# A change to a kernel

A Trainium2 kernel in Tile for eight cores. Each change is traced through the code before it is run; then its result is given, and at the end why.

## The reference

~~~python
import numpy as np
import jax
import jax.numpy as jnp
def _softmax(x, axis=-1):
    return jax.nn.softmax(x, axis=axis)
def _gelu(x):
    return jax.nn.gelu(x, approximate=True)
def _silu(x):
    return jax.nn.silu(x)
def _sigmoid(x):
    return jax.nn.sigmoid(x)
def _layernorm(x, axis=-1, eps=1e-05):
    m = jnp.mean(x, axis=axis, keepdims=True)
    v = jnp.var(x, axis=axis, keepdims=True)
    return (x - m) / jnp.sqrt(v + eps)
def _scatter_add(tgt, idx, src, axis=0):
    return tgt.at[idx].add(src)
def _segment_sum(src, seg, n):
    return jax.ops.segment_sum(src, seg, n)
kernel_name = 'mk_seq_preln_d1_jaxref_r8_93ebb0'
def setup_float32(seed: int=0):
    np.random.seed(seed)
    _w = jnp.asarray
    def _L0_attn_setup():
        import jax, jax.numpy as jnp
        import numpy as np
        from jax import lax
        N_EMBD = 128
        N_HEAD = 16
        HEAD_DIM = N_EMBD // N_HEAD
        EPS = 1e-06
        B, T = (4, 256)
        def _feature_map(x):
            return jax.nn.elu(x) + 1.0
        key = jax.random.key(0)
        ks = jax.random.split(key, 5)
        scale = 1.0 / np.sqrt(N_EMBD)
        return {'x': jax.random.normal(ks[0], (B, T, N_EMBD), jnp.float32), 'W_attn': jax.random.normal(ks[1], (N_EMBD, 3 * N_EMBD), jnp.float32) * scale, 'b_attn': jax.random.normal(ks[2], (3 * N_EMBD,), jnp.float32) * 0.01, 'W_proj': jax.random.normal(ks[3], (N_EMBD, N_EMBD), jnp.float32) * scale, 'b_proj': jax.random.normal(ks[4], (N_EMBD,), jnp.float32) * 0.01}
    _L0_attn_in = _L0_attn_setup()
    def _L0_ffn_setup():
        import jax, jax.numpy as jnp
        import numpy as np
        B, S, D = (4, 256, 128)
        EXP = 4
        H = EXP * D
        E = 8
        TOP_K = 2
        key = jax.random.key(0)
        ks = jax.random.split(key, 8)
        scale1 = 1.0 / np.sqrt(D)
        scale2 = 1.0 / np.sqrt(H)
        x = jax.random.normal(ks[0], (B, S, D), dtype=jnp.float32)
        W1 = jax.random.uniform(ks[1], (E, D, H), jnp.float32, -scale1, scale1)
        b1 = jax.random.uniform(ks[2], (E, H), jnp.float32, -scale1, scale1)
        W2 = jax.random.uniform(ks[3], (E, H, D), jnp.float32, -scale2, scale2)
        b2 = jax.random.uniform(ks[4], (E, D), jnp.float32, -scale2, scale2)
        Wr = jax.random.uniform(ks[5], (D, E), jnp.float32, -scale1, scale1)
        br = jax.random.uniform(ks[6], (E,), jnp.float32, -scale1, scale1)
        return {'input_emb': x, 'W1': W1, 'b1': b1, 'W2': W2, 'b2': b2, 'Wr': Wr, 'br': br}
    _L0_ffn_in = _L0_ffn_setup()
    _d = {'L0_attn_x': _L0_attn_in['x'], 'L0_attn_W_attn': _L0_attn_in['W_attn'], 'L0_attn_b_attn': _L0_attn_in['b_attn'], 'L0_attn_W_proj': _L0_attn_in['W_proj'], 'L0_attn_b_proj': _L0_attn_in['b_proj'], 'L0_ffn_W1': _L0_ffn_in['W1'], 'L0_ffn_b1': _L0_ffn_in['b1'], 'L0_ffn_W2': _L0_ffn_in['W2'], 'L0_ffn_b2': _L0_ffn_in['b2'], 'L0_ffn_Wr': _L0_ffn_in['Wr'], 'L0_ffn_br': _L0_ffn_in['br']}
    _x0 = _d['L0_attn_x']
    _d['L0_attn_x'] = jax.random.normal(jax.random.fold_in(jax.random.key(0), 1), (16, 256, 128), dtype=_x0.dtype)
    del _x0
    return _d
def reference_float32(L0_attn_x, L0_attn_W_attn, L0_attn_b_attn, L0_attn_W_proj, L0_attn_b_proj, L0_ffn_W1, L0_ffn_b1, L0_ffn_W2, L0_ffn_b2, L0_ffn_Wr, L0_ffn_br):
    def _L0_attn_ref(x, W_attn, b_attn, W_proj, b_proj):
        import jax, jax.numpy as jnp
        import numpy as np
        from jax import lax
        N_EMBD = 128
        N_HEAD = 16
        HEAD_DIM = N_EMBD // N_HEAD
        EPS = 1e-06
        B, T = (4, 256)
        def _feature_map(x):
            return jax.nn.elu(x) + 1.0
        Bb, Tt, C = x.shape
        qkv = x @ W_attn + b_attn
        q, k, v = jnp.split(qkv, 3, axis=-1)
        def to_heads(t):
            return t.reshape(Bb, Tt, N_HEAD, HEAD_DIM).transpose(1, 0, 2, 3)
        q = _feature_map(to_heads(q))
        k = _feature_map(to_heads(k))
        v = to_heads(v)
        def step(carry, inp):
            kv, ksum = carry
            qt, kt, vt = inp
            kv = kv + kt[..., :, None] * vt[..., None, :]
            ksum = ksum + kt
            num = jnp.einsum('bhi,bhij->bhj', qt, kv)
            den = jnp.einsum('bhi,bhi->bh', qt, ksum)[..., None] + EPS
            return ((kv, ksum), num / den)
        init = (jnp.zeros((Bb, N_HEAD, HEAD_DIM, HEAD_DIM), x.dtype), jnp.zeros((Bb, N_HEAD, HEAD_DIM), x.dtype))
        _, y = lax.scan(step, init, (q, k, v))
        y = y.transpose(1, 0, 2, 3).reshape(Bb, Tt, C)
        return y @ W_proj + b_proj
    def _L0_ffn_ref(input_emb, W1, b1, W2, b2, Wr, br):
        import jax, jax.numpy as jnp
        import numpy as np
        B, S, D = (4, 256, 128)
        EXP = 4
        H = EXP * D
        E = 8
        TOP_K = 2
        logits = jnp.einsum('bsd,de->bse', input_emb, Wr) + br
        route_w = jax.nn.softmax(logits, axis=-1)
        _, topk_idx = jax.lax.top_k(route_w, TOP_K)
        mask = jax.nn.one_hot(topk_idx, E, dtype=route_w.dtype).sum(-2)
        routed = route_w * mask
        routed = routed / routed.sum(axis=-1, keepdims=True)
        h = jax.nn.relu(jnp.einsum('bsd,edh->ebsh', input_emb, W1) + b1[:, None, None, :])
        expert_out = jnp.einsum('ebsh,ehd->ebsd', h, W2) + b2[:, None, None, :]
        return jnp.einsum('bse,ebsd->bsd', routed, expert_out)
    x = L0_attn_x
    x = x + _L0_attn_ref(_layernorm(x, axis=-1), L0_attn_W_attn, L0_attn_b_attn, L0_attn_W_proj, L0_attn_b_proj)
    x = x + _L0_ffn_ref(_layernorm(x, axis=-1), L0_ffn_W1, L0_ffn_b1, L0_ffn_W2, L0_ffn_b2, L0_ffn_Wr, L0_ffn_br)
    return x
_drawn_inputs = setup_float32
def setup_float32(seed=0):
    import zlib
    import numpy as np
    out = dict(_drawn_inputs(seed))
    spreads = {}
    factors = {'L0_attn_b_attn': 3.594, 'L0_attn_b_proj': 3.761, 'L0_ffn_b1': 3.826, 'L0_ffn_b2': 3.225}
    for name, (base, spread) in spreads.items():
        noise = np.random.default_rng([zlib.crc32(name.encode()), seed]).standard_normal(out[name].shape)
        drawn = base * np.exp(spread * noise) if base else spread * noise
        out[name] = jnp.asarray(drawn.astype(out[name].dtype))
    for name, factor in factors.items():
        out[name] = (out[name] * factor).astype(out[name].dtype)
    return out
def setup_inputs():
    return {k: jnp.asarray(v).astype(jnp.bfloat16) for k, v in setup_float32(0).items()}
def reference(**inputs):
    out = reference_float32(**{k: v.astype(jnp.float32) for k, v in inputs.items()})
    return jax.tree.map(lambda v: v.astype(jnp.bfloat16), out)
~~~

## The kernel

This version passes the check below.

~~~python
import ml_dtypes
import numpy as np
from concourse import bass, mybir
from concourse.libnrt import (
    CoreAddress,
    get_dma_mask_from_physical,
    logical_to_physical_core_id,
)
BF = mybir.dt.bfloat16
F32 = mybir.dt.float32
ACT = mybir.ActivationFunctionType
ALU = mybir.AluOpType
AX = mybir.AxisListType
RANKS = ("core_a", "core_b", "hbm")
C_ID, C_TRI, C_BLK, C_ONE, C_M64, C_RM = 0, 128, 256, 384, 512, 576
C_END = 580
def input_shard_spec():
    return {"L0_attn_x": (RANKS, None, None)}
def _consts():
    c = np.zeros((128, C_END), np.float32)
    p = np.arange(128)
    c[:, C_ID:C_ID + 128] = np.eye(128)
    c[:, C_TRI:C_TRI + 128] = p[:, None] <= p[None, :]
    c[:, C_BLK:C_BLK + 128] = (p[:, None] // 8) == (p[None, :] // 8)
    c[:, C_ONE:C_ONE + 128] = 1.0
    c[:, C_M64:C_M64 + 64] = (p[:, None] % 64) <= np.arange(64)[None, :]
    c[:, C_RM:C_RM + 4] = ((p[:, None] % 32) // 8) == np.arange(4)[None, :]
    return c.astype(ml_dtypes.bfloat16)
def kernel(tc, ins, outs):
    nc = tc.nc
    out = outs[0]
    x = ins["L0_attn_x"]
    PE, V, S, G = nc.tensor, nc.vector, nc.scalar, nc.gpsimd
    with (
        tc.tile_pool(name="w", bufs=1) as wp,
        tc.tile_pool(name="act", bufs=2) as ap,
        tc.tile_pool(name="hp", bufs=4) as hp,
        tc.tile_pool(name="psg", bufs=3, space=bass.MemoryType.PSUM) as psg,
        tc.tile_pool(name="pss", bufs=2, space=bass.MemoryType.PSUM) as pss,
        tc.tile_pool(name="psy", bufs=3, space=bass.MemoryType.PSUM) as psy,
    ):
        xs = [wp.tile([128, 2, 128], BF, name=f"xs{b}") for b in range(2)]
        cst = wp.tile([128, C_END], BF, name="cst")
        wat = wp.tile([128, 384], BF, name="wat")
        wpr = wp.tile([128, 128], BF, name="wpr")
        wr = wp.tile([128, 8], BF, name="wr")
        w1 = [wp.tile([128, 512], BF, name=f"w1_{e}") for e in range(8)]
        w2 = [wp.tile([128, 4, 128], BF, name=f"w2_{e}") for e in range(8)]
        brow = wp.tile([2, 384], BF, name="brow")
        bprow = wp.tile([1, 128], BF, name="bprow")
        brr = wp.tile([1, 8], BF, name="brr")
        b1r = wp.tile([32, 128], BF, name="b1r")
        b2r = wp.tile([8, 128], BF, name="b2r")
        b1t = wp.tile([128, 32], F32, name="b1t")
        eps5 = wp.tile([128, 1], F32, name="eps5")
        eps6 = wp.tile([128, 1], F32, name="eps6")
        neg1 = wp.tile([128, 1], F32, name="neg1")
        one2 = wp.tile([2, 256], BF, name="one2")
        every = wp.tile([128, 8, 4, 128], BF, name="every")
        res = [wp.tile([128, 2, 128], BF, name=f"res{b}") for b in range(2)]
        table = nc.inline_tensor(_consts(), name="own_consts")
        V.memset(eps5[:], 1e-5)
        V.memset(eps6[:], 1e-6)
        V.memset(neg1[:], -1.0)
        V.memset(one2[:], 1.0)
        V.memset(brow[:], 1.0)
        warm = ap.tile([128, 1], F32, name="warm")
        S.activation(warm[:], eps5[:], ACT.Ln, bias=eps5[:])
        for b in range(2):
            nc.sync.dma_start(out=xs[b][:], in_=x[b].rearrange("(n p) d -> p n d", p=128))
        nc.scalar.dma_start(out=cst[:], in_=table[:])
        nc.scalar.dma_start(out=wat[:], in_=ins["L0_attn_W_attn"][:, :])
        nc.gpsimd.dma_start(out=brow[0:1, :], in_=ins["L0_attn_b_attn"].rearrange("(o n) -> o n", o=1))
        nc.gpsimd.dma_start(out=bprow[:], in_=ins["L0_attn_b_proj"].rearrange("(o n) -> o n", o=1))
        nc.sync.dma_start(out=wpr[:], in_=ins["L0_attn_W_proj"][:, :])
        nc.gpsimd.dma_start(out=wr[:], in_=ins["L0_ffn_Wr"][:, :])
        nc.gpsimd.dma_start(out=brr[:], in_=ins["L0_ffn_br"].rearrange("(o n) -> o n", o=1))
        nc.gpsimd.dma_start(out=b1r[:], in_=ins["L0_ffn_b1"].rearrange("e (c p) -> (e c) p", p=128))
        nc.gpsimd.dma_start(out=b2r[:], in_=ins["L0_ffn_b2"][:, :])
        for e in range(8):
            nc.sync.dma_start(out=w1[e][:], in_=ins["L0_ffn_W1"][e])
            nc.sync.dma_start(out=w2[e][:], in_=ins["L0_ffn_W2"][e].rearrange("(c p) d -> p c d", p=128))
        G.memset(every[:], 0.0)
        ident = cst[:, C_ID:C_ID + 128]
        tri = cst[:, C_TRI:C_TRI + 128]
        blk = cst[:, C_BLK:C_BLK + 128]
        ones = cst[:, C_ONE:C_ONE + 128]
        m64 = cst[:, C_M64:C_M64 + 64]
        def layernorm(src, dst, b, tag):
            st = ap.tile([128, 2, 6], F32, name=f"st{tag}")
            mv = ap.tile([128, 2, 2], F32, name=f"mv{tag}")
            ln = ap.tile([128, 2], F32, name=f"ln{tag}")
            rs = ap.tile([128, 2], F32, name=f"rs{tag}")
            for n in range(2):
                V.bn_stats(out=st[:, n, :], in_=src[:, n, :])
                V.bn_aggr(out=mv[:, n, :], in_=st[:, n, :])
            S.activation(ln[:], mv[:, :, 1], ACT.Ln, bias=eps5[:])
            S.activation(rs[:], ln[:], ACT.Exp, scale=-0.5)
            for n in range(2):
                V.tensor_scalar(dst[:, n, :], src[:, n, :], mv[:, n, 0:1], rs[:, n:n + 1], ALU.subtract, ALU.mult)
        def transpose2(src, dst):
            tp = psg.tile([128, 256], BF, name="tp", tag="g")
            for n in range(2):
                PE.transpose(tp[:, n * 128:(n + 1) * 128], src[:, n, :], ident)
            S.activation(dst[:], tp[:], ACT.Copy)
        b1p = psg.tile([128, 32], BF, name="b1p", tag="g")
        PE.transpose(b1p[:], b1r[:], cst[0:32, C_ID:C_ID + 32])
        V.tensor_copy(b1t[:], b1p[:])
        state = {}
        def attention(b):
            xn = ap.tile([128, 2, 128], BF, name="xn")
            layernorm(xs[b], xn, b, "a")
            xt = ap.tile([128, 256], BF, name="xt")
            transpose2(xn, xt)
            def feature(ps, dst, shape, name):
                ex = ap.tile(shape, F32, name=name)
                S.activation(ex[:], ps, ACT.Exp, bias=neg1[:])
                V.scalar_tensor_tensor(dst, ex[:], 1.0, ps, ALU.min, ALU.max)
            qk = psg.tile([128, 512], F32, name="qk", tag="g")
            for j in range(2):
                o = qk[:, j * 256:(j + 1) * 256]
                PE.matmul(o, brow[:, j * 128:(j + 1) * 128], one2[:], start=True, stop=False)
                PE.matmul(o, wat[:, j * 128:(j + 1) * 128], xt[:], start=False, stop=True)
            qkf = ap.tile([128, 512], BF, name="qkf")
            feature(qk[:], qkf[:], [128, 512], "qke")
            qf, kf = qkf[:, 0:256], qkf[:, 256:512]
            kv = psg.tile([128, 2, 256], F32, name="kv", tag="g")
            for n in range(2):
                PE.matmul(kv[:, n, :], one2[:, 0:128], brow[:, 128:384], start=True, stop=False)
                PE.matmul(kv[:, n, :], xt[:, n * 128:(n + 1) * 128], wat[:, 128:384], start=False, stop=True)
            kt = ap.tile([128, 2, 128], BF, name="kt")
            feature(kv[:, :, 0:128], kt[:], [128, 2, 128], "kte")
            vt = ap.tile([128, 2, 128], BF, name="vt")
            vm = ap.tile([128, 2, 4, 128], BF, name="vm")
            G.memset(vm[:], 0.0)
            V.tensor_scalar(vt[:], kv[:, :, 128:256], 1.0, None, ALU.subtract)
            for n in range(2):
                src = kv[:, n, 128:256].rearrange("p (g r j) -> p r g j", g=4, r=4)
                for r in range(4):
                    dst = vm[:, n, r, :].rearrange("p (g r j) -> p r g j", g=4, r=4)
                    G.tensor_copy(dst[:, r], vt[:, n, :].rearrange("p (g r j) -> p r g j", g=4, r=4)[:, r])
            qm = ap.tile([128, 4, 256], BF, name="qm")
            for r in range(4):
                V.tensor_scalar(qm[:, r, :], qf, cst[:, C_RM + r:C_RM + r + 1], None, ALU.mult)
            sc = ap.tile([128, 4, 2, 4, 64], BF, name="sc")
            for g in range(4):
                ps = pss.tile([128, 512], F32, name="ps", tag="s")
                for n in range(2):
                    for c in range(2):
                        t0 = n * 128 + c * 64
                        PE.matmul(
                            ps[64 * c:64 * c + 64, n * 256:(n + 1) * 256],
                            kf[32 * g:32 * g + 32, t0:t0 + 64],
                            qm[32 * g:32 * g + 32, :, t0:t0 + 64],
                            start=True, stop=True, skip_group_check=True,
                            tile_position=(32 * g, 64 * c),
                        )
                V.tensor_tensor(
                    sc[:, g].rearrange("p n r t -> p (n r) t"),
                    ps[:].rearrange("p (a t) -> p a t", t=64),
                    m64.unsqueeze(1).broadcast_to([128, 8, 64]),
                    ALU.mult,
                )
            cd = psg.tile([128, 512], F32, name="cd", tag="g")
            cum, den = cd[:, 0:256], cd[:, 256:512]
            PE.matmul(cum[:, 0:128], kt[:, 0, :], tri, start=True, stop=True)
            PE.matmul(cum[:, 128:256], kt[:, 0, :], ones, start=True, stop=False)
            PE.matmul(cum[:, 128:256], kt[:, 1, :], tri, start=False, stop=True)
            qc = ap.tile([128, 256], BF, name="qc")
            V.tensor_tensor(qc[:], cum, qf, ALU.mult)
            PE.matmul(den, blk, qc[:], start=True, stop=True)
            dl = ap.tile([128, 256], F32, name="dl")
            rd = ap.tile([128, 256], F32, name="rd")
            S.activation(dl[:], den, ACT.Ln, bias=eps6[:])
            S.activation(rd[:], dl[:], ACT.Exp, scale=-1.0)
            sp = psg.tile([128, 3, 128], F32, name="sp", tag="g")
            PE.matmul(sp[:, 0, :], kt[0:64, 0, :], vt[0:64, 0, :], start=True, stop=True)
            PE.matmul(sp[:, 1, :], kt[:, 0, :], vt[:, 0, :], start=True, stop=True)
            PE.matmul(sp[:, 2, :], kt[:, 0, :], vt[:, 0, :], start=True, stop=False)
            PE.matmul(sp[:, 2, :], kt[0:64, 1, :], vt[0:64, 1, :], start=False, stop=True)
            stt = ap.tile([128, 3, 128], BF, name="stt")
            V.tensor_tensor(stt[:], sp[:], blk.unsqueeze(1).broadcast_to([128, 3, 128]), ALU.mult)
            yn = ap.tile([128, 256], BF, name="yn")
            ynv = yn[:].rearrange("p (n c t) -> p c n t", n=2, c=2)
            rdv = rd[:].rearrange("p (n c t) -> p c n t", n=2, c=2)
            for c in range(2):
                yp = psy.tile([128, 2, 64], F32, name="yp", tag="y")
                for n in range(2):
                    ch = 2 * n + c
                    if ch:
                        PE.matmul(yp[:, n, :], stt[:, ch - 1, :], qf[:, ch * 64:ch * 64 + 64],
                                  start=(n == (0 if c else 1)), stop=False, skip_group_check=True)
                for n in range(2):
                    ch = 2 * n + c
                    for g in range(4):
                        for r in range(4):
                            PE.matmul(
                                yp[32 * g:32 * g + 32, n, :],
                                vm[64 * c:64 * c + 64, n, r, 32 * g:32 * g + 32],
                                sc[64 * c:64 * c + 64, g, n, r, :],
                                start=False, stop=(r == 3), skip_group_check=True,
                                tile_position=(64 * c, 32 * g),
                            )
                V.tensor_tensor(ynv[:, c], yp[:], rdv[:, c], ALU.mult)
            xp = psg.tile([128, 2, 128], F32, name="xp", tag="g")
            for n in range(2):
                PE.matmul(xp[:, n, :], one2[0:1, 0:128], bprow[:], start=True, stop=False)
                PE.matmul(xp[:, n, :], ident, xs[b][:, n, :], start=False, stop=False)
                PE.matmul(xp[:, n, :], yn[:, n * 128:(n + 1) * 128], wpr[:], start=False, stop=True)
            x1 = ap.tile([128, 2, 128], F32, name="x1")
            V.tensor_copy(x1[:], xp[:])
            xn2 = ap.tile([128, 2, 128], BF, name="xn2")
            layernorm(x1, xn2, b, "b")
            xt2 = ap.tile([128, 256], BF, name="xt2")
            transpose2(xn2, xt2)
            lg = psg.tile([128, 2, 8], F32, name="lg", tag="g")
            for n in range(2):
                PE.matmul(lg[:, n, :], one2[0:1, 0:128], brr[:], start=True, stop=False)
                PE.matmul(lg[:, n, :], xt2[:, n * 128:(n + 1) * 128], wr[:], start=False, stop=True)
            m8 = ap.tile([128, 2, 8], F32, name="m8")
            df = ap.tile([128, 2, 8], F32, name="df")
            mk = ap.tile([128, 2, 8], F32, name="mk")
            r8 = ap.tile([128, 2, 8], F32, name="r8")
            rb = ap.tile([128, 2, 8], BF, name="rb")
            sm = ap.tile([128, 2], F32, name="sm")
            for n in range(2):
                V.max(m8[:, n, :], lg[:, n, :])
            V.tensor_tensor(df[:], lg[:], m8[:, :, 0:1].broadcast_to([128, 2, 8]), ALU.subtract)
            V.tensor_tensor(mk[:], lg[:], m8[:, :, 1:2].broadcast_to([128, 2, 8]), ALU.is_ge)
            S.activation(df[:], df[:], ACT.Exp)
            V.tensor_tensor(mk[:], mk[:], df[:], ALU.mult)
            V.tensor_reduce(sm[:], mk[:], AX.X, ALU.add)
            V.reciprocal(sm[:], sm[:])
            V.tensor_tensor(r8[:], mk[:], sm[:].unsqueeze(2).broadcast_to([128, 2, 8]), ALU.mult)
            V.tensor_copy(rb[:], r8[:])
            rtp = psg.tile([8, 256], BF, name="rtp", tag="g")
            for n in range(2):
                PE.transpose(rtp[:, n * 128:(n + 1) * 128], rb[:, n, :], ident)
            rt = ap.tile([8, 256], BF, name="rt")
            V.tensor_copy(rt[:], rtp[:])
            bp = psg.tile([128, 2, 128], F32, name="bp", tag="g")
            for n in range(2):
                PE.matmul(bp[:, n, :], rt[:, n * 128:(n + 1) * 128], b2r[:], start=True, stop=True)
            acc = ap.tile([128, 2, 128], F32, name="acc")
            V.tensor_tensor(acc[:], bp[:], x1[:], ALU.add)
            state[b] = (xt2, r8, acc)
        def moe(b):
            xt2, r8, acc = state[b]
            for e in range(8):
                ht = hp.tile([128, 4, 256], BF, name="ht")
                for c2 in range(2):
                    hps = psg.tile([128, 2, 256], F32, name="hps", tag="g")
                    for k in range(2):
                        c = 2 * c2 + k
                        PE.matmul(hps[:, k, :], w1[e][:, c * 128:(c + 1) * 128], xt2[:], start=True, stop=True)
                        bias = b1t[:, e * 4 + c:e * 4 + c + 1]
                        if c == 3:
                            V.tensor_scalar(ht[:, c, :], hps[:, k, :], bias, 0.0, ALU.add, ALU.max)
                        else:
                            S.activation(ht[:, c, :], hps[:, k, :], ACT.Relu, bias=bias)
                yo = psy.tile([128, 2, 128], F32, name="yo", tag="y")
                for n in range(2):
                    for c in range(4):
                        PE.matmul(yo[:, n, :], ht[:, c, n * 128:(n + 1) * 128], w2[e][:, c, :],
                                  start=(c == 0), stop=(c == 3))
                    dst = res[b] if e == 7 else acc
                    V.scalar_tensor_tensor(dst[:, n, :], yo[:, n, :], r8[:, n, e:e + 1], acc[:, n, :],
                                           ALU.mult, ALU.add)
        def send(b, cc, recv):
            for arm in tc.SwitchCoreId([mybir.EngineType.Pool], n=128):
                r = arm.logical % 8
                if r == 0:
                    cc.wait_entry_barrier(synchronizes=[])
                    cc.wait_inc(recv, 4 * 8 + 3 * 16, acquire=[every[:, :, 2 * b:2 * b + 2, :]])
                else:
                    dst = logical_to_physical_core_id(arm.logical - r, arm.node_id_4)
                    to = CoreAddress.from_physical(dst)
                    cc.remote_dma(
                        every[:, r, 2 * b:2 * b + 2, :], res[b][:], remote_sem=recv,
                        pid=to.pnc, routing_id=to.rid,
                        dma_engine_mask=get_dma_mask_from_physical(arm.pa.phys, dst),
                    )
        outv = out.rearrange("(r b) (n p) d -> b p r n d", r=8, p=128)
        attention(0)
        attention(1)
        with tc.collective(replica_groups=[list(range(8))], shared_outs=[every[:]], sems=2) as cc:
            for b in range(2):
                moe(b)
                send(b, cc, cc.sems[b])
                nc.sync.dma_start(out=outv[b, :, 0], in_=res[b][:])
                for r in range(1, 8):
                    eng = nc.sync if r % 2 else nc.scalar
                    eng.dma_start(out=outv[b, :, r], in_=every[:, r, 2 * b:2 * b + 2, :])
~~~

## The check

Each version is built for the chip and then run in the instruction-level simulator with its race detector on. The run must end, and the outputs must be finite and agree with the reference within bounds. A version can fail by a data race, a semaphore race, a deadlock, NaN or inf, wrong values, a read of memory that it has not written, or a refusal by the build. The simulator fills memory that was never written with NaN and refuses most reads of bytes that still belong to an earlier tile. Tile gives a tile its slot at its first write; tiles of one tag take their slots in the order in which the code first writes them, while other ready work may be reordered; a deadlock over slots is found when the kernel is built.

## Change 1, to the kernel above

~~~diff
--- before.py
+++ after.py
@@ -12,18 +12,20 @@
 ALU = mybir.AluOpType
 AX = mybir.AxisListType
 RANKS = ("core_a", "core_b", "hbm")
-C_ID, C_TRI, C_BLK, C_ONE, C_M64, C_RM = 0, 128, 256, 384, 512, 576
-C_END = 580
+C_ID, C_TRI, C_BLK, C_ONE, C_M64, C_NEG, C_RM = 0, 128, 256, 384, 512, 576, 640
+C_END = 644
 def input_shard_spec():
     return {"L0_attn_x": (RANKS, None, None)}
 def _consts():
     c = np.zeros((128, C_END), np.float32)
     p = np.arange(128)
+    t64 = np.arange(64)
     c[:, C_ID:C_ID + 128] = np.eye(128)
     c[:, C_TRI:C_TRI + 128] = p[:, None] <= p[None, :]
     c[:, C_BLK:C_BLK + 128] = (p[:, None] // 8) == (p[None, :] // 8)
     c[:, C_ONE:C_ONE + 128] = 1.0
-    c[:, C_M64:C_M64 + 64] = (p[:, None] % 64) <= np.arange(64)[None, :]
+    c[:, C_M64:C_M64 + 64] = (p[:, None] % 64) <= t64[None, :]
+    c[:, C_NEG:C_NEG + 64] = np.where((p[:, None] % 64) <= t64[None, :], 0.0, -1e38)
     c[:, C_RM:C_RM + 4] = ((p[:, None] % 32) // 8) == np.arange(4)[None, :]
     return c.astype(ml_dtypes.bfloat16)
 def kernel(tc, ins, outs):
@@ -36,57 +38,80 @@
         tc.tile_pool(name="act", bufs=2) as ap,
         tc.tile_pool(name="hp", bufs=4) as hp,
         tc.tile_pool(name="psg", bufs=3, space=bass.MemoryType.PSUM) as psg,
-        tc.tile_pool(name="pss", bufs=2, space=bass.MemoryType.PSUM) as pss,
-        tc.tile_pool(name="psy", bufs=3, space=bass.MemoryType.PSUM) as psy,
+        tc.tile_pool(name="psh", bufs=3, space=bass.MemoryType.PSUM) as psh,
+        tc.tile_pool(name="psy", bufs=2, space=bass.MemoryType.PSUM) as psy,
     ):
+        S.preload_act_table_set("natural_log_exp_and_others")
         xs = [wp.tile([128, 2, 128], BF, name=f"xs{b}") for b in range(2)]
         cst = wp.tile([128, C_END], BF, name="cst")
         wat = wp.tile([128, 384], BF, name="wat")
         wpr = wp.tile([128, 128], BF, name="wpr")
+        wr0 = wp.tile([128, 8], BF, name="wr0")
+        wrb = wp.tile([128, 8], BF, name="wrb")
         wr = wp.tile([128, 8], BF, name="wr")
-        w1 = [wp.tile([128, 512], BF, name=f"w1_{e}") for e in range(8)]
-        w2 = [wp.tile([128, 4, 128], BF, name=f"w2_{e}") for e in range(8)]
+        w1r = [wp.tile([128, 4, 512], BF, name=f"w1r{h}") for h in range(2)]
+        w1b = [wp.tile([128, 4, 512], BF, name=f"w1b{h}") for h in range(2)]
+        w1 = [wp.tile([128, 4, 128], BF, name=f"w1_{e}") for e in range(8)]
+        w2 = [wp.tile([128, 4, 4, 128], BF, name=f"w2_{h}") for h in range(2)]
         brow = wp.tile([2, 384], BF, name="brow")
         bprow = wp.tile([1, 128], BF, name="bprow")
-        brr = wp.tile([1, 8], BF, name="brr")
-        b1r = wp.tile([32, 128], BF, name="b1r")
         b2r = wp.tile([8, 128], BF, name="b2r")
-        b1t = wp.tile([128, 32], F32, name="b1t")
         eps5 = wp.tile([128, 1], F32, name="eps5")
         eps6 = wp.tile([128, 1], F32, name="eps6")
         neg1 = wp.tile([128, 1], F32, name="neg1")
         one2 = wp.tile([2, 256], BF, name="one2")
+        xn2s = [wp.tile([128, 2, 128], BF, name=f"xn2_{b}") for b in range(2)]
+        vms = [wp.tile([128, 2, 4, 128], BF, name=f"vm{b}") for b in range(2)]
         every = wp.tile([128, 8, 4, 128], BF, name="every")
         res = [wp.tile([128, 2, 128], BF, name=f"res{b}") for b in range(2)]
         table = nc.inline_tensor(_consts(), name="own_consts")
+        W1, W2 = ins["L0_ffn_W1"], ins["L0_ffn_W2"]
+        V.memset(brow[:], 1.0)
         V.memset(eps5[:], 1e-5)
         V.memset(eps6[:], 1e-6)
         V.memset(neg1[:], -1.0)
         V.memset(one2[:], 1.0)
-        V.memset(brow[:], 1.0)
-        warm = ap.tile([128, 1], F32, name="warm")
-        S.activation(warm[:], eps5[:], ACT.Ln, bias=eps5[:])
+        for h in range(2):
+            V.memset(w1b[h][96:128], 0.0)
+        V.memset(wrb[:], 0.0)
+        def row(ap1, n):
+            return ap1.rearrange("(o n) -> o n", o=1)
         for b in range(2):
-            nc.sync.dma_start(out=xs[b][:], in_=x[b].rearrange("(n p) d -> p n d", p=128))
+            nc.sync.dma_start(out=xs[b][:], in_=x[b].rearrange("(p n) d -> p n d", n=2))
         nc.scalar.dma_start(out=cst[:], in_=table[:])
         nc.scalar.dma_start(out=wat[:], in_=ins["L0_attn_W_attn"][:, :])
-        nc.gpsimd.dma_start(out=brow[0:1, :], in_=ins["L0_attn_b_attn"].rearrange("(o n) -> o n", o=1))
-        nc.gpsimd.dma_start(out=bprow[:], in_=ins["L0_attn_b_proj"].rearrange("(o n) -> o n", o=1))
+        nc.scalar.dma_start(out=brow[0:1, :], in_=row(ins["L0_attn_b_attn"], 384))
+        nc.scalar.dma_start(out=bprow[:], in_=row(ins["L0_attn_b_proj"], 128))
         nc.sync.dma_start(out=wpr[:], in_=ins["L0_attn_W_proj"][:, :])
-        nc.gpsimd.dma_start(out=wr[:], in_=ins["L0_ffn_Wr"][:, :])
-        nc.gpsimd.dma_start(out=brr[:], in_=ins["L0_ffn_br"].rearrange("(o n) -> o n", o=1))
-        nc.gpsimd.dma_start(out=b1r[:], in_=ins["L0_ffn_b1"].rearrange("e (c p) -> (e c) p", p=128))
+        for h in range(2):
+            es = slice(4 * h, 4 * h + 4)
+            nc.sync.dma_start(out=w1r[h][0:127], in_=W1[es, 0:127].rearrange("e p f -> p e f"))
+            nc.sync.dma_start(out=w1b[h][0:127], in_=W1[es, 127:128].rearrange("e p f -> p e f").broadcast_to([127, 4, 512]))
+            if h == 0:
+                nc.sync.dma_start(out=w1r[0][127:128], in_=ins["L0_ffn_b1"][0:4].rearrange("(o e) f -> o e f", o=1))
+                nc.sync.dma_start(out=w1r[1][127:128], in_=ins["L0_ffn_b1"][4:8].rearrange("(o e) f -> o e f", o=1))
+            nc.sync.dma_start(out=w2[h][:].rearrange("p e c d -> p e (c d)"),
+                              in_=W2[es].rearrange("e (p c) d -> p e (c d)", c=4))
+        nc.gpsimd.dma_start(out=wr0[0:127], in_=ins["L0_ffn_Wr"][0:127, :])
+        nc.gpsimd.dma_start(out=wr0[127:128], in_=row(ins["L0_ffn_br"], 8))
+        nc.gpsimd.dma_start(out=wrb[0:127], in_=ins["L0_ffn_Wr"][127:128, :].broadcast_to([127, 8]))
         nc.gpsimd.dma_start(out=b2r[:], in_=ins["L0_ffn_b2"][:, :])
-        for e in range(8):
-            nc.sync.dma_start(out=w1[e][:], in_=ins["L0_ffn_W1"][e])
-            nc.sync.dma_start(out=w2[e][:], in_=ins["L0_ffn_W2"][e].rearrange("(c p) d -> p c d", p=128))
-        G.memset(every[:], 0.0)
+        for b in range(2):
+            G.memset(vms[b][:], 0.0)
+            G.memset(xn2s[b][:, :, 127:128], 1.0)
+        G.tensor_tensor(wr[:], wr0[:], wrb[:], ALU.subtract)
+        V.memset(every[:], 0.0)
+        def fix_w1(e):
+            h, k = divmod(e, 4)
+            v = "p (q c) -> p c q"
+            G.tensor_tensor(w1[e][:], w1r[h][:, k].rearrange(v, c=4), w1b[h][:, k].rearrange(v, c=4), ALU.subtract)
         ident = cst[:, C_ID:C_ID + 128]
         tri = cst[:, C_TRI:C_TRI + 128]
         blk = cst[:, C_BLK:C_BLK + 128]
         ones = cst[:, C_ONE:C_ONE + 128]
         m64 = cst[:, C_M64:C_M64 + 64]
-        def layernorm(src, dst, b, tag):
+        neg = cst[:, C_NEG:C_NEG + 64]
+        def layernorm(src, dst, tag, w):
             st = ap.tile([128, 2, 6], F32, name=f"st{tag}")
             mv = ap.tile([128, 2, 2], F32, name=f"mv{tag}")
             ln = ap.tile([128, 2], F32, name=f"ln{tag}")
@@ -94,57 +119,63 @@
             for n in range(2):
                 V.bn_stats(out=st[:, n, :], in_=src[:, n, :])
                 V.bn_aggr(out=mv[:, n, :], in_=st[:, n, :])
+            yield
             S.activation(ln[:], mv[:, :, 1], ACT.Ln, bias=eps5[:])
             S.activation(rs[:], ln[:], ACT.Exp, scale=-0.5)
-            for n in range(2):
-                V.tensor_scalar(dst[:, n, :], src[:, n, :], mv[:, n, 0:1], rs[:, n:n + 1], ALU.subtract, ALU.mult)
-        def transpose2(src, dst):
-            tp = psg.tile([128, 256], BF, name="tp", tag="g")
-            for n in range(2):
-                PE.transpose(tp[:, n * 128:(n + 1) * 128], src[:, n, :], ident)
-            S.activation(dst[:], tp[:], ACT.Copy)
-        b1p = psg.tile([128, 32], BF, name="b1p", tag="g")
-        PE.transpose(b1p[:], b1r[:], cst[0:32, C_ID:C_ID + 32])
-        V.tensor_copy(b1t[:], b1p[:])
+            yield
+            for n in range(2):
+                V.tensor_scalar(dst[:, n, 0:w], src[:, n, 0:w], mv[:, n, 0:1], rs[:, n:n + 1], ALU.subtract, ALU.mult)
+            yield
         state = {}
         def attention(b):
             xn = ap.tile([128, 2, 128], BF, name="xn")
-            layernorm(xs[b], xn, b, "a")
+            yield from layernorm(xs[b], xn, "a", 128)
             xt = ap.tile([128, 256], BF, name="xt")
-            transpose2(xn, xt)
-            def feature(ps, dst, shape, name):
-                ex = ap.tile(shape, F32, name=name)
-                S.activation(ex[:], ps, ACT.Exp, bias=neg1[:])
-                V.scalar_tensor_tensor(dst, ex[:], 1.0, ps, ALU.min, ALU.max)
+            tp = psg.tile([128, 256], BF, name="tp", tag="g")
+            for n in range(2):
+                PE.transpose(tp[:, n * 128:(n + 1) * 128], xn[:, n, :], ident)
+            S.activation(xt[:].rearrange("d (p n) -> d n p", n=2), tp[:].rearrange("d (n p) -> d n p", n=2), ACT.Copy)
+            yield
             qk = psg.tile([128, 512], F32, name="qk", tag="g")
             for j in range(2):
                 o = qk[:, j * 256:(j + 1) * 256]
                 PE.matmul(o, brow[:, j * 128:(j + 1) * 128], one2[:], start=True, stop=False)
                 PE.matmul(o, wat[:, j * 128:(j + 1) * 128], xt[:], start=False, stop=True)
+            qke = ap.tile([128, 512], F32, name="qke")
+            S.activation(qke[:], qk[:], ACT.Exp, bias=neg1[:])
+            yield
+            vp = psg.tile([128, 2, 128], F32, name="vp", tag="g")
+            for n in range(2):
+                PE.matmul(vp[:, n, :], one2[0:1, 0:128], brow[0:1, 256:384], start=True, stop=False)
+                PE.matmul(vp[:, n, :], xt[:, n * 128:(n + 1) * 128], wat[:, 256:384], start=False, stop=True)
+            vt = ap.tile([128, 2, 128], BF, name="vt")
+            vm = vms[b]
+            S.activation(vt[:], vp[:], ACT.Copy)
+            for r in range(4):
+                v = "p n (g r j) -> p r n g j"
+                vs = vt[:].rearrange(v, g=4, r=4)[:, r]
+                vd = vm[:, :, r, :].rearrange(v, g=4, r=4)[:, r]
+                G.tensor_copy(vd, vs)
             qkf = ap.tile([128, 512], BF, name="qkf")
-            feature(qk[:], qkf[:], [128, 512], "qke")
             qf, kf = qkf[:, 0:256], qkf[:, 256:512]
-            kv = psg.tile([128, 2, 256], F32, name="kv", tag="g")
-            for n in range(2):
-                PE.matmul(kv[:, n, :], one2[:, 0:128], brow[:, 128:384], start=True, stop=False)
-                PE.matmul(kv[:, n, :], xt[:, n * 128:(n + 1) * 128], wat[:, 128:384], start=False, stop=True)
+            V.scalar_tensor_tensor(qkf[:], qke[:], 1.0, qk[:], ALU.min, ALU.max)
+            yield
+            ktp = psg.tile([128, 2, 128], BF, name="ktp", tag="g")
+            for n in range(2):
+                PE.transpose(ktp[:, n, :], kf[:, n * 128:(n + 1) * 128], ident)
             kt = ap.tile([128, 2, 128], BF, name="kt")
-            feature(kv[:, :, 0:128], kt[:], [128, 2, 128], "kte")
-            vt = ap.tile([128, 2, 128], BF, name="vt")
-            vm = ap.tile([128, 2, 4, 128], BF, name="vm")
-            G.memset(vm[:], 0.0)
-            V.tensor_scalar(vt[:], kv[:, :, 128:256], 1.0, None, ALU.subtract)
-            for n in range(2):
-                src = kv[:, n, 128:256].rearrange("p (g r j) -> p r g j", g=4, r=4)
-                for r in range(4):
-                    dst = vm[:, n, r, :].rearrange("p (g r j) -> p r g j", g=4, r=4)
-                    G.tensor_copy(dst[:, r], vt[:, n, :].rearrange("p (g r j) -> p r g j", g=4, r=4)[:, r])
+            S.activation(kt[:], ktp[:], ACT.Copy)
             qm = ap.tile([128, 4, 256], BF, name="qm")
             for r in range(4):
                 V.tensor_scalar(qm[:, r, :], qf, cst[:, C_RM + r:C_RM + r + 1], None, ALU.mult)
+            yield
             sc = ap.tile([128, 4, 2, 4, 64], BF, name="sc")
-            for g in range(4):
-                ps = pss.tile([128, 512], F32, name="ps", tag="s")
+            def scores(g):
+                ps = psh.tile([128, 512], F32, name="ps", tag="h")
+                on_act = g % 2 == 0
+                if on_act:
+                    PE.matmul(ps[:], ident, neg.unsqueeze(1).broadcast_to([128, 8, 64]),
+                              start=True, stop=False, skip_group_check=True)
                 for n in range(2):
                     for c in range(2):
                         t0 = n * 128 + c * 64
@@ -152,15 +183,21 @@
                             ps[64 * c:64 * c + 64, n * 256:(n + 1) * 256],
                             kf[32 * g:32 * g + 32, t0:t0 + 64],
                             qm[32 * g:32 * g + 32, :, t0:t0 + 64],
-                            start=True, stop=True, skip_group_check=True,
+                            start=not on_act, stop=True, skip_group_check=True,
                             tile_position=(32 * g, 64 * c),
                         )
-                V.tensor_tensor(
-                    sc[:, g].rearrange("p n r t -> p (n r) t"),
-                    ps[:].rearrange("p (a t) -> p a t", t=64),
-                    m64.unsqueeze(1).broadcast_to([128, 8, 64]),
-                    ALU.mult,
-                )
+                if on_act:
+                    S.activation(sc[:, g].rearrange("p n r t -> p (n r t)"), ps[:], ACT.Relu)
+                else:
+                    V.tensor_tensor(
+                        sc[:, g].rearrange("p n r t -> p (n r) t"),
+                        ps[:].rearrange("p (a t) -> p a t", t=64),
+                        m64.unsqueeze(1).broadcast_to([128, 8, 64]),
+                        ALU.mult,
+                    )
+            scores(0)
+            scores(1)
+            yield
             cd = psg.tile([128, 512], F32, name="cd", tag="g")
             cum, den = cd[:, 0:256], cd[:, 256:512]
             PE.matmul(cum[:, 0:128], kt[:, 0, :], tri, start=True, stop=True)
@@ -168,11 +205,17 @@
             PE.matmul(cum[:, 128:256], kt[:, 1, :], tri, start=False, stop=True)
             qc = ap.tile([128, 256], BF, name="qc")
             V.tensor_tensor(qc[:], cum, qf, ALU.mult)
+            yield
+            scores(2)
+            yield
+            scores(3)
+            yield
             PE.matmul(den, blk, qc[:], start=True, stop=True)
             dl = ap.tile([128, 256], F32, name="dl")
             rd = ap.tile([128, 256], F32, name="rd")
             S.activation(dl[:], den, ACT.Ln, bias=eps6[:])
             S.activation(rd[:], dl[:], ACT.Exp, scale=-1.0)
+            yield
             sp = psg.tile([128, 3, 128], F32, name="sp", tag="g")
             PE.matmul(sp[:, 0, :], kt[0:64, 0, :], vt[0:64, 0, :], start=True, stop=True)
             PE.matmul(sp[:, 1, :], kt[:, 0, :], vt[:, 0, :], start=True, stop=True)
@@ -180,47 +223,57 @@
             PE.matmul(sp[:, 2, :], kt[0:64, 1, :], vt[0:64, 1, :], start=False, stop=True)
             stt = ap.tile([128, 3, 128], BF, name="stt")
             V.tensor_tensor(stt[:], sp[:], blk.unsqueeze(1).broadcast_to([128, 3, 128]), ALU.mult)
+            yield
             yn = ap.tile([128, 256], BF, name="yn")
             ynv = yn[:].rearrange("p (n c t) -> p c n t", n=2, c=2)
             rdv = rd[:].rearrange("p (n c t) -> p c n t", n=2, c=2)
+            yps = [psy.tile([128, 2, 64], F32, name="yp", tag="y") for c in range(2)]
             for c in range(2):
-                yp = psy.tile([128, 2, 64], F32, name="yp", tag="y")
                 for n in range(2):
                     ch = 2 * n + c
                     if ch:
-                        PE.matmul(yp[:, n, :], stt[:, ch - 1, :], qf[:, ch * 64:ch * 64 + 64],
+                        PE.matmul(yps[c][:, n, :], stt[:, ch - 1, :], qf[:, ch * 64:ch * 64 + 64],
                                   start=(n == (0 if c else 1)), stop=False, skip_group_check=True)
-                for n in range(2):
-                    ch = 2 * n + c
+            for n in range(2):
+                for r in range(4):
                     for g in range(4):
-                        for r in range(4):
+                        for c in range(2):
                             PE.matmul(
-                                yp[32 * g:32 * g + 32, n, :],
+                                yps[c][32 * g:32 * g + 32, n, :],
                                 vm[64 * c:64 * c + 64, n, r, 32 * g:32 * g + 32],
                                 sc[64 * c:64 * c + 64, g, n, r, :],
                                 start=False, stop=(r == 3), skip_group_check=True,
                                 tile_position=(64 * c, 32 * g),
                             )
-                V.tensor_tensor(ynv[:, c], yp[:], rdv[:, c], ALU.mult)
+            for c in range(2):
+                V.tensor_tensor(ynv[:, c], yps[c][:], rdv[:, c], ALU.mult)
+            yield
             xp = psg.tile([128, 2, 128], F32, name="xp", tag="g")
+            ynn = yn[:].rearrange("k (p n) -> k n p", n=2)
             for n in range(2):
                 PE.matmul(xp[:, n, :], one2[0:1, 0:128], bprow[:], start=True, stop=False)
                 PE.matmul(xp[:, n, :], ident, xs[b][:, n, :], start=False, stop=False)
-                PE.matmul(xp[:, n, :], yn[:, n * 128:(n + 1) * 128], wpr[:], start=False, stop=True)
-            x1 = ap.tile([128, 2, 128], F32, name="x1")
-            V.tensor_copy(x1[:], xp[:])
-            xn2 = ap.tile([128, 2, 128], BF, name="xn2")
-            layernorm(x1, xn2, b, "b")
+                PE.matmul(xp[:, n, :], ynn[:, n, :], wpr[:], start=False, stop=True)
+            yield
+            xn2 = xn2s[b]
+            yield from layernorm(xp, xn2, "b", 127)
             xt2 = ap.tile([128, 256], BF, name="xt2")
-            transpose2(xn2, xt2)
+            tp = psg.tile([128, 256], BF, name="tp", tag="g")
+            for n in range(2):
+                PE.transpose(tp[:, n * 128:(n + 1) * 128], xn2[:, n, :], ident)
+            S.activation(xt2[:], tp[:], ACT.Copy)
+            r8 = ap.tile([128, 2, 8], F32, name="r8")
+            acc = ap.tile([128, 2, 128], F32, name="acc")
+            state[b] = (xt2, r8, acc, xp)
+            yield
+        def router(b):
+            xt2, r8, acc, xp = state[b]
             lg = psg.tile([128, 2, 8], F32, name="lg", tag="g")
             for n in range(2):
-                PE.matmul(lg[:, n, :], one2[0:1, 0:128], brr[:], start=True, stop=False)
-                PE.matmul(lg[:, n, :], xt2[:, n * 128:(n + 1) * 128], wr[:], start=False, stop=True)
+                PE.matmul(lg[:, n, :], xt2[:, n * 128:(n + 1) * 128], wr[:], start=True, stop=True)
             m8 = ap.tile([128, 2, 8], F32, name="m8")
             df = ap.tile([128, 2, 8], F32, name="df")
             mk = ap.tile([128, 2, 8], F32, name="mk")
-            r8 = ap.tile([128, 2, 8], F32, name="r8")
             rb = ap.tile([128, 2, 8], BF, name="rb")
             sm = ap.tile([128, 2], F32, name="sm")
             for n in range(2):
@@ -228,44 +281,54 @@
             V.tensor_tensor(df[:], lg[:], m8[:, :, 0:1].broadcast_to([128, 2, 8]), ALU.subtract)
             V.tensor_tensor(mk[:], lg[:], m8[:, :, 1:2].broadcast_to([128, 2, 8]), ALU.is_ge)
             S.activation(df[:], df[:], ACT.Exp)
+            yield
             V.tensor_tensor(mk[:], mk[:], df[:], ALU.mult)
             V.tensor_reduce(sm[:], mk[:], AX.X, ALU.add)
             V.reciprocal(sm[:], sm[:])
             V.tensor_tensor(r8[:], mk[:], sm[:].unsqueeze(2).broadcast_to([128, 2, 8]), ALU.mult)
             V.tensor_copy(rb[:], r8[:])
+            yield
             rtp = psg.tile([8, 256], BF, name="rtp", tag="g")
             for n in range(2):
                 PE.transpose(rtp[:, n * 128:(n + 1) * 128], rb[:, n, :], ident)
             rt = ap.tile([8, 256], BF, name="rt")
             V.tensor_copy(rt[:], rtp[:])
-            bp = psg.tile([128, 2, 128], F32, name="bp", tag="g")
-            for n in range(2):
-                PE.matmul(bp[:, n, :], rt[:, n * 128:(n + 1) * 128], b2r[:], start=True, stop=True)
-            acc = ap.tile([128, 2, 128], F32, name="acc")
-            V.tensor_tensor(acc[:], bp[:], x1[:], ALU.add)
-            state[b] = (xt2, r8, acc)
+            yield
+            for n in range(2):
+                PE.matmul(xp[:, n, :], rt[:, n * 128:(n + 1) * 128], b2r[:], start=False, stop=True, skip_group_check=True)
+            S.activation(acc[:], xp[:], ACT.Copy)
+            yield
         def moe(b):
-            xt2, r8, acc = state[b]
-            for e in range(8):
+            xt2, r8, acc, xp = state[b]
+            def up(e):
                 ht = hp.tile([128, 4, 256], BF, name="ht")
                 for c2 in range(2):
-                    hps = psg.tile([128, 2, 256], F32, name="hps", tag="g")
+                    hps = psh.tile([128, 2, 256], F32, name="hps", tag="h")
                     for k in range(2):
-                        c = 2 * c2 + k
-                        PE.matmul(hps[:, k, :], w1[e][:, c * 128:(c + 1) * 128], xt2[:], start=True, stop=True)
-                        bias = b1t[:, e * 4 + c:e * 4 + c + 1]
-                        if c == 3:
-                            V.tensor_scalar(ht[:, c, :], hps[:, k, :], bias, 0.0, ALU.add, ALU.max)
-                        else:
-                            S.activation(ht[:, c, :], hps[:, k, :], ACT.Relu, bias=bias)
+                        PE.matmul(hps[:, k, :], w1[e][:, 2 * c2 + k, :], xt2[:], start=True, stop=True)
+                    dst = ht[:, 2 * c2:2 * c2 + 2, :]
+                    if (2 * e + c2) % 6 == 5:
+                        V.tensor_scalar(dst, hps[:], 0.0, None, ALU.max)
+                    else:
+                        S.activation(dst, hps[:], ACT.Relu)
+                return ht
+            def down(e, ht):
                 yo = psy.tile([128, 2, 128], F32, name="yo", tag="y")
                 for n in range(2):
                     for c in range(4):
-                        PE.matmul(yo[:, n, :], ht[:, c, n * 128:(n + 1) * 128], w2[e][:, c, :],
+                        PE.matmul(yo[:, n, :], ht[:, c, n * 128:(n + 1) * 128], w2[e // 4][:, e % 4, c, :],
                                   start=(c == 0), stop=(c == 3))
                     dst = res[b] if e == 7 else acc
                     V.scalar_tensor_tensor(dst[:, n, :], yo[:, n, :], r8[:, n, e:e + 1], acc[:, n, :],
                                            ALU.mult, ALU.add)
+            ht = up(0)
+            yield
+            for e in range(8):
+                nxt = up(e + 1) if e < 7 else None
+                yield
+                down(e, ht)
+                ht = nxt
+                yield
         def send(b, cc, recv):
             for arm in tc.SwitchCoreId([mybir.EngineType.Pool], n=128):
                 r = arm.logical % 8
@@ -280,14 +343,43 @@
                         pid=to.pnc, routing_id=to.rid,
                         dma_engine_mask=get_dma_mask_from_physical(arm.pa.phys, dst),
                     )
-        outv = out.rearrange("(r b) (n p) d -> b p r n d", r=8, p=128)
-        attention(0)
-        attention(1)
+        outv = out.rearrange("(r b) (p n) d -> b p r n d", r=8, n=2)
+        def store(b):
+            nc.sync.dma_start(out=outv[b, :, 0], in_=res[b][:])
+            for r in range(1, 8):
+                nc.sync.dma_start(out=outv[b, :, r], in_=every[:, r, 2 * b:2 * b + 2, :])
+        def step(gen, k=1):
+            for _ in range(k):
+                if next(gen, gen) is gen:
+                    return False
+            return True
+        def weave(main, side, k=1):
+            alive = True
+            while step(main):
+                if alive:
+                    alive = step(side, k)
+            while alive:
+                alive = step(side, k)
+        LAG = 3
+        a0, a1 = attention(0), attention(1)
+        step(a0, LAG)
+        for e in range(8):
+            fix_w1(e)
+        while step(a0):
+            step(a1)
         with tc.collective(replica_groups=[list(range(8))], shared_outs=[every[:]], sems=2) as cc:
-            for b in range(2):
-                moe(b)
-                send(b, cc, cc.sems[b])
-                nc.sync.dma_start(out=outv[b, :, 0], in_=res[b][:])
-                for r in range(1, 8):
-                    eng = nc.sync if r % 2 else nc.scalar
-                    eng.dma_start(out=outv[b, :, r], in_=every[:, r, 2 * b:2 * b + 2, :])
+            m0 = moe(0)
+            step(m0)
+            rt0 = router(0)
+            weave(rt0, a1)
+            def rest():
+                yield from a1
+                yield from router(1)
+            weave(m0, rest(), 2)
+            send(0, cc, cc.sems[0])
+            store(0)
+            m1 = moe(1)
+            while step(m1):
+                pass
+            send(1, cc, cc.sems[1])
+            store(1)
~~~

### Trace

1. Hunks in order.
 - Constants: `C_NEG` added at 576, `C_RM` moves to 640, `C_END` becomes 644.
 - Pools: `pss` (2) goes, `psh` (3) comes, `psy` falls from 3 to 2, `psg` stays 3.
 - Weights: `w1r`, `w1b`, `w1`, `w2`, `wr0`, `wrb`, `wr` replace the direct loads; `brr`, `b1r`, `b1t` go; `xn2s` and `vms` become persistent.
 - Loads: `x` uses token `2p+n`; `every` is zeroed by `V`; `fix_w1` runs on `G`.
 - `layernorm` and `attention` become generators; `xt`, `vp`, `ktp` and `scores` are reworked.
 - `yps`: two tiles at once, loop order n, r, g, c.
 - `xp`: stays live through `router`, which adds the bias matmul into it; `x1` and `bp` go.
 - `moe` is split into `up` and `down`; the driver interleaves `a0`, `a1`, `m0` and the routers; stores all go on `nc.sync`.

2. Constants. `neg` holds 0 or -1e38, finite in bf16. `cst` has 644 columns and `C_RM + 3` is 643, so it fits. PSUM is 3 + 3 + 2 = 8 banks, exactly the eight there are.

3. Token order. `xs[b][p, n]` is token 2p+n. The write `xt[:].rearrange("d (p n) -> d n p", n=2)` puts column (n, p) of `tp` at 2p+n, so `xt` is in time order, as the scores and `tri` need. Later `ynn` takes columns 2p+n of `yn`, so `xp[p, n]` is token 2p+n again, matching the residual, and `outv` uses `(p n)`. It agrees at both ends.

4. Folded weights. Does row 127 hold the right thing? A normalised row sums to zero, so feature 127 is minus the sum of the others: subtracting weight row 127 from rows 0–126 is right up to rounding. Partition 127 of `w1r` is `b1`, of `wr0` is `br`. `w1b[h][96:128]` is zeroed before the DMA to 0:127, leaving row 127 zero, and `wrb` likewise. `G.memset(xn2s[b][:, :, 127:128], 1.0)` supplies the one, and `layernorm(..., 127)` leaves that column alone. Both `w1r` bias rows are loaded in the trip h = 0. All bytes are written before `fix_w1`. The rounding of `wr` adds an error of the same order as that of bf16 `xn2`.

5. Hidden order. `w1[e][:, c, q]` is hidden unit 4q+c by `"p (q c) -> p c q"`. `w2[h]` comes from `"e (p c) d"`, so `[q, e, c]` is row 4q+c. They match, and `e // 4`, `e % 4` reach expert 7 as (1, 3).

6. Scores. For g = 0 the identity matmul with `start=True` fills all 512 columns with 0 or -1e38 and sets every bit. The four tiled matmuls use `start=not on_act` = False, so they add. Relu turns masked entries to 0, and unmasked ones are sums of products of positive features, so they pass unchanged. For g = 1 the old masking remains. Each `ps` has one row group g among its tiled matmuls. No fault.

7. `vp`, `ktp`, `vm`. `brow[0:1, 256:384]` is the bias without the row of ones, so dropping the subtraction of 1.0 is right. `kt` is the transpose of `kf`, bf16 in and bf16 out, even contiguous runs. `vd` and `vs` both have shape [128, 2, 4, 8], all SBUF, legal on GpSimd; the zeros come from `G.memset(vms[b][:], 0.0)`. Closed.

8. `yps`. For c = 0 the start is at n = 1, for c = 1 at n = 0. The other column half never starts. The Trainium skill's PSUM page says a first matmul clears the written bits, not the data, over the whole 2 KiB bank in the quadrants written, so the unstarted half is overwritten on its first matmul. For c = 0, n = 0, r = 0 overwrites and r = 1..3 add. Row tile 64c goes only to `yps[c]`, so the two row tiles use different banks. Correct, and the code relies on the bank-wide clear.

9. Slots of tag "g". `a0` runs 3 steps alone, then alternates one step each with `a1`. At `a0` step 9 the live tiles are `qk` of 1 and `cd` of 0; `a1` step 6 adds `vp`: three. `cd` of 0 ends at `a0` step 12. `xp` of 0 opens at `a0` step 15 beside `cd` of 1, which ends at `a1` step 12; then `sp` of 1 is second. `xp` of 1 opens at `a1` step 15; `tp` of 0 at `a0` step 19 is third. In `weave(rt0, a1)`, `lg`, then `rtp`, then `tp` of 1 each take the third slot after the one before has had its last read in code order. Router 1 has only its own `xp` plus one. Never four. Tag "y" needs two for `yps`, and `yo` comes after both pairs; tag "h" tiles are consumed in the step that writes them. No deadlock from these counts.

10. `xp`, built n by n. Trip n = 0: the bias matmul `start=True` clears the bank and sets columns 0–127; two more add. Trip n = 1: `PE.matmul(xp[:, n, :], one2[0:1, 0:128], bprow[:], start=True, stop=False)` clears again. `xp` is [128, 2, 128] fp32, 1024 bytes, so both halves lie in one bank, and M = 128 covers all four quadrants. The bits of columns 0–127 are now clear, their data intact; only columns 128–255 get set again. `bn_stats` and `tensor_scalar` therefore still read correct values.

11. What does the router then add to? `PE.matmul(xp[:, n, :], rt[...], b2r[:], start=False, stop=True, skip_group_check=True)`. For n = 0 the bits are clear, so the matmul overwrites: columns 0–127 become only the routed `b2`. For n = 1 the bits are set and it adds. Does anything between set the bits of columns 0–127? Only reads by `V` touch `xp` there, and VectorE and ScalarE do not change the bits. Other matmuls write other tiles, which hold other banks while `xp` lives. `skip_group_check=True` waives the group check. Nothing restores them.

12. Consequence. `S.activation(acc[:], xp[:], ACT.Copy)` gives `acc[:, 0, :]` without `x1`. `down` adds the experts, and `res[b][:, 0, :]` lacks x plus attention for every even token of both batches. The magnitude lost is about one unit per element, and the values stay finite.

13. Remaining places. `V.memset(every[:], 0.0)` moves from Pool to Vector; whether the collective's entry waits for it lies in `tc.collective(shared_outs=[every[:]])`, whose body is not printed. The receive count 4·8 + 3·16 is untouched. `yield from a1` on an ended generator returns at once. `(2 * e + c2) % 6 == 5` only picks the engine of the Relu.

14. Weighing. One fault is certain on every schedule, since PE order fixes it: the second `start=True` in `xp` clears the first half's bits, and the later accumulate overwrites that half. No build refusal, deadlock or race shows ahead of it in the printed lines. The forecast is finite, wrong values in every even token.

Verdict before the run: it gives wrong values (chance of passing: 4 in 100).

### Result

The version gave wrong values.

~~~text
AssertionError: relative error 6.951567e-01 > 2e-2
assert 0.6951567434188217 < 0.02
~~~

## Trying a fix

Steps 10 to 12 found this fault. The relative error 6.951567e-01 against 2e-2 is of the size expected when `acc[:, 0, :]` lacks its residual. One `start=True` over both halves of `xp` supplies every written bit, and later matmuls overlap it.

~~~diff
--- before.py
+++ after.py
@@ -251,8 +251,9 @@
             xp = psg.tile([128, 2, 128], F32, name="xp", tag="g")
             ynn = yn[:].rearrange("k (p n) -> k n p", n=2)
-            for n in range(2):
-                PE.matmul(xp[:, n, :], one2[0:1, 0:128], bprow[:], start=True, stop=False)
-                PE.matmul(xp[:, n, :], ident, xs[b][:, n, :], start=False, stop=False)
-                PE.matmul(xp[:, n, :], ynn[:, n, :], wpr[:], start=False, stop=True)
+            PE.matmul(xp[:], one2[0:1, 0:128], bprow[:].unsqueeze(1).broadcast_to([1, 2, 128]),
+                      start=True, stop=False, skip_group_check=True)
+            for n in range(2):
+                PE.matmul(xp[:, n, :], ident, xs[b][:, n, :], start=False, stop=False, skip_group_check=True)
+                PE.matmul(xp[:, n, :], ynn[:, n, :], wpr[:], start=False, stop=True, skip_group_check=True)
             yield
             xn2 = xn2s[b]
~~~

The single bias matmul clears the bank once and sets all 256 columns, so residual, projection and routed `b2` all add. The broadcast operand has the form already used for `neg`, and 256 columns fit one bank; no slot count changes. Remaining risks are a fault the wrong values hid: the `every` memset on Vector against the collective's entry, or rounding in the folded `wr` flipping a near-tied expert. Both look smaller than the cured fault. Chance of passing: 82 in 100.

The patched version passed the check.

The run confirms that one bias matmul over all of `xp`, with the later ones adding, passes the check; the patched version was not run on a chip. It cures the fault and keeps all of the change. It gives up the group check on these `xp` matmuls; no run tested whether the added `skip_group_check=True` is needed. A separate `bp` tile, added to an SBUF copy of `xp` as before the change, should also mend it, but it was not run and would undo part of the change.

## Why change 1 failed

The deciding rule is the one that the Trainium skill's PSUM page gives: a first matmul clears the written bits over bank × quadrants, and a matmul without it overwrites where the bit is clear.

Before the change nothing was added to `xp` once both halves were built. `x1` copied it out, and the routed bias went to its own tile `bp`, whose sum with `x1` VectorE formed, so the cleared bits were never used.

The page measured the rule on trn2, so a chip would be harmed as well, with no error raised.

The trace in hindsight. Steps 10 to 12 decided it and reached the real cause. Step 9's "Router 1 has only its own `xp` plus one" holds, because `weave(rt0, a1)` steps `a1` until it has ended, so the `yield from a1` in `rest` opens no tile, as step 13 says. Step 13 left the ordering of `V.memset(every[:], 0.0)` open on an unprinted body; the patched version has the same line, so the check accepts it. The build found no deadlock over slots, in agreement with step 9.

To carry over. When a change keeps a PSUM tile alive for a later accumulate with `start=False`, check whether, since a matmul last wrote those bytes, another has started a group elsewhere in the same bank and quadrants, because that clears the bits and turns the add into an overwrite.
